# A change to a kernel

A Trainium2 kernel in raw Bass. Each change is traced through the code before it is run; then its result is given, and at the end why.

## The inputs

From the reference program:

~~~python
kernel_name = 'mk_adaln_d1_jaxref_r8_2db6c0'
_drawn_inputs = setup_inputs
def setup_inputs(seed: int=0):
    np.random.seed(seed)
    _w = jnp.asarray
    def _L0_attn_setup():
        import jax, jax.numpy as jnp
        import numpy as np
        BH = 32
        BW = 32
        key = jax.random.key(seed)
        k1, k2, k3, k4 = jax.random.split(key, 4)
        B, S, K, N = (2, 256, 512, 512)
        data = jax.random.normal(k1, (B, S, K), dtype=jnp.float32)
        weight = jax.random.normal(k2, (N, K), dtype=jnp.float32) * 0.02
        bias = jax.random.normal(k3, (N,), dtype=jnp.float32) * 0.02
        Nb, Kb = (N // BH, K // BW)
        block_on = jax.random.uniform(k4, (Nb, Kb)) < 0.3
        mask = jnp.repeat(jnp.repeat(block_on, BH, axis=0), BW, axis=1).astype(jnp.int32)
        return {'data': data, 'mask': mask, 'weight': weight, 'bias': bias}
    _L0_attn_in = _L0_attn_setup()
    def _L0_ffn_setup():
        import jax, jax.numpy as jnp
        import numpy as np
        DIM = 512
        HID = 1376
        R = 16
        SCALING = 32.0 / 16.0
        def _lora_linear(x, w, a, b):
            base = jnp.einsum('bsd,od->bso', x, w)
            low = jnp.einsum('bsr,or->bso', jnp.einsum('bsd,rd->bsr', x, a), b)
            return base + low * SCALING
        key = jax.random.key(seed)
        ks = jax.random.split(key, 10)
        s_in = 1.0 / np.sqrt(DIM)
        s_hid = 1.0 / np.sqrt(HID)
        return {'x': jax.random.normal(ks[0], (4, 256, DIM), jnp.float32), 'w1': jax.random.normal(ks[1], (HID, DIM), jnp.float32) * s_in, 'w3': jax.random.normal(ks[2], (HID, DIM), jnp.float32) * s_in, 'w2': jax.random.normal(ks[3], (DIM, HID), jnp.float32) * s_hid, 'lora_A1': jax.random.normal(ks[4], (R, DIM), jnp.float32) * s_in, 'lora_B1': jax.random.normal(ks[5], (HID, R), jnp.float32) * 0.02, 'lora_A3': jax.random.normal(ks[6], (R, DIM), jnp.float32) * s_in, 'lora_B3': jax.random.normal(ks[7], (HID, R), jnp.float32) * 0.02, 'lora_A2': jax.random.normal(ks[8], (R, HID), jnp.float32) * s_hid, 'lora_B2': jax.random.normal(ks[9], (DIM, R), jnp.float32) * 0.02}
    _L0_ffn_in = _L0_ffn_setup()
    _L0_c = _w((lambda *s: np.random.randn(*s).astype(np.float32) * 0.05)(2, 512))
    _L0_wmod = _w((lambda *s: np.random.randn(*s).astype(np.float32) * 0.05)(512, 6 * 512) * 512 ** (-0.5))
    _d = {'L0_attn_data': _L0_attn_in['data'], 'L0_attn_mask': _L0_attn_in['mask'], 'L0_attn_weight': _L0_attn_in['weight'], 'L0_attn_bias': _L0_attn_in['bias'], 'L0_ffn_w1': _L0_ffn_in['w1'], 'L0_ffn_w3': _L0_ffn_in['w3'], 'L0_ffn_w2': _L0_ffn_in['w2'], 'L0_ffn_lora_A1': _L0_ffn_in['lora_A1'], 'L0_ffn_lora_B1': _L0_ffn_in['lora_B1'], 'L0_ffn_lora_A3': _L0_ffn_in['lora_A3'], 'L0_ffn_lora_B3': _L0_ffn_in['lora_B3'], 'L0_ffn_lora_A2': _L0_ffn_in['lora_A2'], 'L0_ffn_lora_B2': _L0_ffn_in['lora_B2'], 'L0_c': _L0_c, 'L0_wmod': _L0_wmod}
    _x0 = _d['L0_attn_data']
    _d['L0_attn_data'] = jax.random.normal(jax.random.fold_in(jax.random.key(seed), 1), (2, 512, 512), dtype=_x0.dtype)
    del _x0
    return _d
def setup_inputs(seed=0):
    import zlib
    import numpy as np
    out = dict(_drawn_inputs(seed))
    spreads = {}
    factors = {'L0_attn_bias': 8.0}
    for name, (base, spread) in spreads.items():
        noise = np.random.default_rng([zlib.crc32(name.encode()), seed]).standard_normal(out[name].shape)
        drawn = base * np.exp(spread * noise) if base else spread * noise
        out[name] = jnp.asarray(drawn.astype(out[name].dtype))
    for name, factor in factors.items():
        out[name] = (out[name] * factor).astype(out[name].dtype)
    return out
~~~

## The kernel

This version passes the check below. Parts that the changes do not touch are left out, as marked.

~~~python
from contextlib import ExitStack
import numpy as np
import concourse.bass as bass
from concourse import mybir
P = 128
ALU = mybir.AluOpType
ACT = mybir.ActivationFunctionType
AX = mybir.AxisListType
F32 = mybir.dt.float32
F32R = mybir.dt.float32r
I32 = mybir.dt.int32
B, S, D, HID, R = 2, 512, 512, 1376, 16
BLOCK = 32
SCALING = 32.0 / 16.0
EPS = 1e-05
GATE_MIN = 0.25
KT = D // P
T = S // P
TILES = B * T
NORMS = 2 * TILES
HT = -(-HID // P)
WIDTH = [min(P, HID - j * P) for j in range(HT)]
NB = D // BLOCK
HALF = D // 2
SLOTS = 4
EARLY_TILES = 2
WARM_MATMULS = 26
RANKS = 4 * R
QUAD = 32
SHIFT_A, SCALE_A, GATE_A, SHIFT_F, SCALE_F, GATE_F = range(6)
# ... lines 31 to 34 left out
LORA_COLS = LORA_A2 + A2_COLS
LORA_EARLY = 3
LORA_CUTS = [(LORA_B13, LORA_B13 + 2 * P), (LORA_A13, LORA_A2 + P), (LORA_B2, LORA_B13),
             (LORA_B13 + 2 * P, LORA_A13), (LORA_A2 + P, LORA_COLS)]
LORA_A = (1, 4)
LORA_RAW = sum(hi - lo for lo, hi in LORA_CUTS[0:LORA_EARLY])
BLOCK_ONES, KEEP_B, KEEP_A = 0, P, P + 1
HALF_ON = P + 2
IDENT = P + 4
MOD_C = IDENT + P
CONST_COLS = MOD_C + B * KT
PASSES = [(0, 0), (1, 0), (0, 1), (1, 1)]
CHUNKS = 12
LOW_DVE = (8, 9, 10, 11)
X1_POOL = (0, 1, 2, 4, 5, 6, 7)
X2_POOL = (0, 1, 2, T, T + 2)
STEP_TURN = {3: 0, 4: 1, 5: 2, 6: 3}
MERGES = [("merge", r) for r in range(3 * HT)]
FIRST_MERGES = 2
FILL_TURN, FILL_COLS, FILL_H = 3, 3, 2
def side_jobs():
    jobs = [MERGES[2]]
    for s in range(HT):
        jobs += MERGES[3 * (s + 1):3 * (s + 2)]
        if s in STEP_TURN:
            jobs.append(("turn", STEP_TURN[s]))
    return jobs
SIDE_JOBS = side_jobs()
SIDE = {job: n for n, job in enumerate(SIDE_JOBS)}
def build(nc, x, mask, weight, bias, ffn, lora, wmod, consts, out):
# ... lines 65 to 67 left out
    with ExitStack() as ctx:
        def sb(name, shape, dt=F32, at=ctx):
            return at.enter_context(nc.sbuf_tensor(name, shape, dt))
        def sem(name):
            return ctx.enter_context(nc.semaphore(name))
# ... lines 73 to 84 left out
        shift = sb("shift", [P, 2, KT, B])
        one_plus = sb("one_plus", [P, 2, KT, B])
# ... lines 87 to 92 left out
        def weight_tiles(js, at):
            for j in js:
                up_hi.append(sb(f"w13_hi{j}", [P, KT, 2, WIDTH[j]], F32R, at))
                up_lo.append(sb(f"w13_lo{j}", [P, KT, 2, WIDTH[j]], F32R, at))
                down_hi.append(sb(f"w2_hi{j}", [P, D], F32R, at))
                down_lo.append(sb(f"w2_lo{j}", [P, D], F32R, at))
# ... lines 99 to 115 left out
            hbuf = sb("hbuf", [P, 2, S], at=early)
# ... lines 117 to 122 left out
        acc = [ctx.enter_context(nc.psum_tensor(f"acc{t}", [P, D], F32)) for t in range(T)]
        up_a = ctx.enter_context(nc.psum_tensor("up_a", [P, S], F32))
        up_b = ctx.enter_context(nc.psum_tensor("up_b", [P, S], F32))
        side = [ctx.enter_context(nc.psum_tensor(f"side{n}", [P, 512], F32)) for n in range(2)]
# ... lines 127 to 132 left out
        wmod_ga_loaded = sem("wmod_ga_loaded")
# ... lines 134 to 156 left out
        cols_ready = sem("cols_ready")
# ... lines 158 to 162 left out
        gate_row_ready = sem("gate_row_ready")
        gate_row_loaded = [sem(f"gate_row_loaded{b}") for b in range(B)]
        stats_ready = sem("stats_ready")
        moments_ready = sem("moments_ready")
        exponent_ready = sem("exponent_ready")
        variance_ready = sem("variance_ready")
        rstd_ready = sem("rstd_ready")
        centre_ready = sem("centre_ready")
        normed = sem("normed")
        normed_by_act = sem("normed_by_act")
        turned = sem("turned")
        h_ready = sem("h_ready")
        high_ready = sem("high_ready")
        low_by_pool = sem("low_by_pool")
        low_by_dve = sem("low_by_dve")
        attn_out = sem("attn_out")
        attn_gated = sem("attn_gated")
        x1_by_pool = sem("x1_by_pool")
        x1_by_dve = sem("x1_by_dve")
        b13_ready = sem("b13_ready")
        merge_out = sem("merge_out")
        merged = sem("merged")
        w_high_ready = sem("w_high_ready")
        w_ready = sem("w_ready")
        h1_out = sem("h1_out")
        silu_ready = sem("silu_ready")
        h3_out = sem("h3_out")
        g_ready = sem("g_ready")
# ... lines 191 to 197 left out
        def f32(ap):
            return ap.bitcast(F32)
        def weight_parts(r):
            j, n = divmod(r, 3)
            if n < 2:
                half = slice(n * KT // 2, (n + 1) * KT // 2)
                src = raw[:, r % SLOTS, 0:KT * WIDTH[j]].rearrange("p (k m n) -> p k m n", k=KT // 2, m=2)
                return src, up_hi[j][:, half], up_lo[j][:, half]
            return raw[0:WIDTH[j], r % SLOTS], down_hi[j][0:WIDTH[j]], down_lo[j][0:WIDTH[j]]
        def lora_place(n):
            start = sum(hi - lo for lo, hi in LORA_CUTS[n // LORA_EARLY * LORA_EARLY:n])
            return lora_raw[:, start:start + LORA_CUTS[n][1] - LORA_CUTS[n][0]]
        front = [up_a, up_b, *side]
        def turn_bank(q):
            i, k = divmod(q, KT)
            return (acc[k], (acc[1], acc[0], acc[2], acc[3])[k], (up_b, up_a, *side)[k])[i]
        def attn_bank(b, t):
            return acc[t] if b else front[t]
        def mask_bank(k):
            return acc[0] if k else side[0]
        def mod_bank(second):
            return up_a if second else up_b
        def merge_bank(r):
            return side[r] if r < FIRST_MERGES else side[SIDE[("merge", r)] % 2]
        def low_done(q):
            by_dve = sum(n in LOW_DVE for n in range(q + 1))
            return (low_by_dve, by_dve) if q in LOW_DVE else (low_by_pool, q + 1 - by_dve)
        def x1_done(n):
            by_pool = sum(m in X1_POOL for m in range(n + 1))
            return (x1_by_pool, by_pool) if n in X1_POOL else (x1_by_dve, n + 1 - by_pool)
        def x2_done(n):
            by_pool = sum(m in X2_POOL for m in range(n + 1))
            return (x2_by_pool, by_pool) if n in X2_POOL else (x2_by_dve, n + 1 - by_pool)
        def gate_rows_out(n):
            return (acc[0][:, P:2 * P], front[1][:, 0:P])[n]
        block = ctx.enter_context(nc.Block())
        @block.sync
        def _(sp):
            def load_x(b):
                for t in range(T):
                    sp.dma_start(xt[:, b, t], x_rows[b, :, t]).then_inc(x_loaded[b][t], 16)
            def load_attention(k):
                sp.dma_start(mask_sb[:, k], mask[:, k]).then_inc(mask_loaded[k], 16)
                sp.dma_start(wa[:, k], weight[:, k]).then_inc(wa_loaded[k], 16)
            def load_lora(n):
                lo, hi = LORA_CUTS[n]
                if n == LORA_EARLY:
                    sp.wait_ge(parts_ready, LORA_EARLY)
                sp.dma_start(lora_place(n), lora[:, lo:hi]).then_inc(lora_loaded[n], 16)
            def load_mod(lo, hi, loaded, ks=slice(0, KT)):
                sp.dma_start(wmod_sb[:, ks, lo * D:hi * D], wmod_rows[:, ks, lo * D:hi * D]).then_inc(loaded, 16)
            load_x(0)
            load_mod(SHIFT_A, GATE_A, wmod_a_loaded[0], slice(0, KT // 2))
            sp.dma_start(mask_sb[:, 0], mask[:, 0]).then_inc(mask_loaded[0], 16)
            load_mod(SHIFT_A, GATE_A, wmod_a_loaded[1], slice(KT // 2, KT))
            sp.dma_start(wa[:, 0], weight[:, 0]).then_inc(wa_loaded[0], 16)
            for k in range(1, KT):
                load_attention(k)
            load_mod(GATE_A, SHIFT_F, wmod_ga_loaded)
            load_x(1)
            load_lora(0)
            load_lora(1)
            load_mod(SHIFT_F, GATE_F, wmod_f_loaded)
            for r in range(3 * HT):
                if r == 2:
                    load_mod(GATE_F, GATE_F + 1, wmod_gf_loaded)
                    load_lora(2)
                elif r == 4:
                    for n in range(LORA_EARLY, len(LORA_CUTS)):
                        load_lora(n)
                if r >= SLOTS:
                    sp.wait_ge(w_ready, r - SLOTS + 1)
                sp.dma_start(raw[:, r % SLOTS], ffn[r]).then_inc(raw_loaded[r % SLOTS], 16)
            for b in range(B):
                sp.wait_ge(*((down_gated, T) if b else (gates_ready, 2)))
                for q in range(KT):
                    row = q * QUAD + b
# ... lines 275 to 282 left out
        def _(pool):
# ... lines 284 to 287 left out
            def root(n, count):
                pool.wait_ge(moments_ready, n + count)
                at = slice(n, n + count)
                nc.gpsimd.tensor_scalar(rstd[:, at], moments[:, at, 1], EPS, None, ALU.add
                                        ).then_inc(variance_ready, count)
                pool.wait_ge(variance_ready, n + count)
                nc.gpsimd.tensor_tensor(rstd[:, at], rstd[:, at], exponent[:, 0:count], ALU.pow
                                        ).then_inc(rstd_ready, count)
            def low(q):
                i, k = divmod(q, KT)
                b, _ = PASSES[i]
                pool.wait_ge(high_ready, q + 1)
                if q < CHUNKS:
                    pool.wait_ge(h_ready, q + 1)
                    src, tile = hbuf[:, q % 2], (slice(None), k)
                else:
                    src = work[:, k].rearrange("p (k s) -> p k s", k=KT)
                    tile = (slice(None), slice(None), slice(k * P, (k + 1) * P))
                nc.gpsimd.tensor_tensor(ht_lo[b][tile], src, f32(ht_hi[b][tile]), ALU.subtract
                                        ).then_inc(low_by_pool, 1)
            def spread(j):
                w = WIDTH[j]
                pool.wait_ge(parts_ready, 1 if j < 2 else len(LORA_CUTS))
                pool.wait_ge(half_on_ready, 1)
                if j:
                    pool.wait_ge(merge_out, 3 * (j - 1) + 2)
                for n in range(2):
                    nc.gpsimd.tensor_scalar(b13[:, n, 0:w],
                                            f32(parts[:, LORA_B13 + j * P:LORA_B13 + j * P + w]),
                                            half_on[:, n:n + 1], None, ALU.mult).then_inc(b13_ready, 1)
            def add_x1(n):
                b, t = divmod(n, T)
                pool.wait_ge(attn_gated, n + 1)
                nc.gpsimd.tensor_tensor(xt[:, b, t], mid[n % T], xt[:, b, t], ALU.add).then_inc(x1_by_pool, 1)
            def add_x2(n):
                b, t = divmod(n, T)
                pool.wait_ge(down_gated, n + 1)
                nc.gpsimd.tensor_tensor(xt[:, b, t], work[:, t], xt[:, b, t], ALU.add).then_inc(x2_by_pool, 1)
            def masked_weight_low(k):
                pool.wait_ge(wa_high_ready, k + 1)
                nc.gpsimd.tensor_tensor(wa_lo[k][:], wa[:, k], f32(wa_hi[k][:]), ALU.subtract).then_inc(wa_ready, 1)
            pool.wait_ge(ones_ready, 1)
            pool.wait_ge(exponent_ready, 1)
            root(0, 2)
            root(2, 2)
            pool.wait_ge(rstd_ready, 2)
            pool.wait_ge(bias_high_ready, 2)
            nc.gpsimd.tensor_tensor(bias_parts[QUAD:QUAD + 1], bias_raw[QUAD:QUAD + 1],
                                    f32(bias_parts[QUAD:QUAD + 1]), ALU.subtract).then_inc(bias_ready, 1)
            pool.wait_ge(bias_ready, 1)
            masked_weight_low(0)
            low(0)
            masked_weight_low(1)
            low(1)
            masked_weight_low(2)
            low(2)
            root(T, 2)
            root(T + 2, 2)
            masked_weight_low(3)
            low(3)
            low(KT)
            low(KT + 1)
            low(KT + 2)
            low(KT + 3)
            add_x1(0)
            add_x1(1)
            add_x1(2)
            root(2 * T, 2)
            root(2 * T + 2, 2)
            spread(0)
            spread(1)
            for n in range(T, TILES):
                if n in X1_POOL:
                    add_x1(n)
            spread(2)
            spread(3)
            root(3 * T, 2)
            root(3 * T + 2, 2)
            spread(4)
            spread(5)
            low(12)
            spread(6)
            low(13)
            spread(7)
            low(14)
            spread(8)
# ... lines 374 to 380 left out
        def _(act):
            act.dma_start(const[:], consts).then_inc(const_loaded, 16)
            for row in range(2):
                act.dma_start(bias_raw[row * QUAD:row * QUAD + 1], bias[row:row + 1]).then_inc(bias_loaded, 16)
            act.wait_ge(const_loaded, 16)
            act.wait_ge(silu_c_cleared, 1)
            nc.scalar.activation(silu_c[:, :, 0:B], const[:, MOD_C:MOD_C + B * KT].rearrange("p (k b) -> p k b", b=B),
                                 ACT.Silu).then_inc(silu_c_ready, 1)
            def bias_high():
                act.wait_ge(bias_loaded, 32)
                act.wait_ge(bias_cleared, 1)
                for row in range(2):
                    at = slice(row * QUAD, row * QUAD + 1)
                    nc.scalar.activation(bias_parts[at], bias_raw[at], ACT.Copy).then_inc(bias_high_ready, 1)
            def mod_evacuate(second):
                act.wait_ge(mod_out, 1 + second)
                nc.scalar.activation(mod_rows[:, second], mod_bank(second)[:, 0:HALF], ACT.Copy
                                     ).then_inc(mod_rows_ready, 1)
            def norm(n):
                i, t = divmod(n, T)
                act.wait_ge(centre_ready, 2 * i + 2)
                if i:
                    act.wait_ge(turned, KT * i)
                nc.scalar.activation(work[:, t], xt[:, PASSES[i][0], t], ACT.Identity, bias=centre[:, n:n + 1],
                                     scale=rstd[:, n:n + 1]).then_inc(normed_by_act, 1)
            def columns_of(q):
                i, k = divmod(q, KT)
                b, second = PASSES[i]
                return shift[:, second, k, b:b + 1], one_plus[:, second, k, b:b + 1]
            def high(q):
                i, k = divmod(q, KT)
                b, second = PASSES[i]
                act.wait_ge(turned, q + 1)
                if second:
                    act.wait_ge(attn_out, T * (b + 1))
                act.wait_ge(cols_ready, 1 + second)
                bias_col, scale = columns_of(q)
                nc.scalar.activation(ht_hi[b][:, k], turn_bank(q)[:], ACT.Identity, bias=bias_col, scale=scale
                                     ).then_inc(high_ready, 1)
            def whole(q):
                act.wait_ge(high_ready, q + 1)
                if q >= 2:
                    act.wait_ge(*low_done(q - 2))
                bias_col, scale = columns_of(q)
                nc.scalar.activation(hbuf[:, q % 2], turn_bank(q)[:], ACT.Identity, bias=bias_col, scale=scale
                                     ).then_inc(h_ready, 1)
            def modulate_tile(t):
                b, second = PASSES[3]
                act.wait_ge(turned, CHUNKS + t + 1)
                act.wait_ge(cols_ready, 2)
                src = side[SIDE[("turn", t)] % 2]
                for k in range(KT):
                    last = nc.scalar.activation(
                        work[:, t, k * P:(k + 1) * P], src[:, k * P:(k + 1) * P], ACT.Identity,
                        bias=shift[:, second, k, b:b + 1], scale=one_plus[:, second, k, b:b + 1])
                last.then_inc(h_ready, 1)
                act.wait_ge(h_ready, CHUNKS + t + 1)
                act.wait_ge(attn_out, TILES)
                nc.scalar.activation(ht_hi[b][:, :, t * P:(t + 1) * P], work[:, t].rearrange("p (k s) -> p k s", k=KT),
                                     ACT.Copy).then_inc(high_ready, 1)
            def weight_high(r):
                act.wait_ge(merged, r + 1)
                src, dst, _ = weight_parts(r)
                nc.scalar.activation(dst, src, ACT.Copy).then_inc(w_high_ready, 1)
            def gate_size(n):
                act.wait_ge(gate_out, n + 1)
                if n:
                    act.wait_ge(gates_ready, 1)
                nc.scalar.activation(gate_abs[:], gate_rows_out(n), ACT.Abs, scale=2.0
                                     ).then_inc(gate_abs_ready, 1)
            def gate_copy(b):
                act.wait_ge(spread_out, b + 1)
                act.wait_ge(block_on_ready, KT)
                nc.scalar.activation(gate_row_a[b], acc[2 + b][:], ACT.Copy).then_inc(gate_row_ready, 1)
            def lora_high(n):
                lo, hi = LORA_CUTS[n]
                act.wait_ge(lora_loaded[n], 16)
                nc.scalar.activation(parts[:, lo:hi], lora_place(n), ACT.Copy).then_inc(parts_high_ready, 1)
            def masked_weight_high(k):
                act.wait_ge(wa_masked, k + 1)
                nc.scalar.activation(wa_hi[k][:], wa[:, k], ACT.Copy).then_inc(wa_high_ready, 1)
            norm(2)
# ... lines 463 to 466 left out
            high(0)
            whole(0)
            masked_weight_high(1)
            high(1)
            whole(1)
            masked_weight_high(2)
            high(2)
            whole(2)
            masked_weight_high(3)
            high(3)
            whole(3)
            gate_size(0)
            norm(T + 2)
            norm(T + 3)
            gate_copy(0)
            gate_copy(1)
            high(4)
            whole(4)
            high(5)
            whole(5)
            high(6)
            whole(6)
            high(7)
            whole(7)
            lora_high(0)
            lora_high(1)
            lora_high(2)
            mod_evacuate(1)
            gate_size(1)
            norm(2 * T)
            norm(2 * T + 1)
            weight_high(0)
            weight_high(1)
            high(8)
            high(9)
            whole(8)
            high(10)
            high(11)
            whole(9)
            whole(10)
            whole(11)
            weight_high(2)
            for n in range(LORA_EARLY, len(LORA_CUTS)):
                lora_high(n)
            for s in range(B * HT):
                w = WIDTH[s % HT]
                more = s + 1 < HT
                act.wait_ge(h1_out, s + 1)
                if s:
                    act.wait_ge(g_low_ready, s)
                nc.scalar.activation(g[0:w], up_a[0:w], ACT.Silu).then_inc(silu_ready, 1)
                if more:
                    weight_high(3 * (s + 1))
                    weight_high(3 * (s + 1) + 1)
                act.wait_ge(g_ready, s + 1)
                nc.scalar.activation(g_hi[s % 2][0:w], g[0:w], ACT.Copy).then_inc(g_high_ready, 1)
                if more:
# ... lines 524 to 527 left out
        def _(dve):
            nc.vector.memset(f32(ht_lo[1][:, 0]), 1.0).then_inc(warm_ready, 1)
            def moment_place(n):
                return {2 * T + 2: 2 * T + 3, 2 * T + 3: 2 * T + 2}.get(n, n)
            def moment(n):
                i, t = divmod(n, T)
                b, second = PASSES[i]
                if second:
                    dve.wait_ge(*x1_done(T * b + t))
                else:
                    dve.wait_ge(x_loaded[b][t], 16)
                at = moment_place(n)
                if at >= 2:
                    dve.wait_ge(moments_ready, at - 1)
                nc.vector.bn_stats(stats[:, at % 2], xt[:, b, t]).then_inc(stats_ready, 1)
                dve.wait_ge(stats_ready, at + 1)
                nc.vector.bn_aggr(moments[:, n], stats[:, at % 2]).then_inc(moments_ready, 1)
            def norm(n):
                i, t = divmod(n, T)
                b, _ = PASSES[i]
                dve.wait_ge(rstd_ready, n + 1)
                if i:
                    dve.wait_ge(turned, KT * i)
                nc.vector.tensor_scalar(work[:, t], xt[:, b, t], moments[:, n, 0:1], rstd[:, n:n + 1],
                                        ALU.subtract, ALU.mult).then_inc(normed, 1)
            def centres(n):
                dve.wait_ge(rstd_ready, n + 2)
                at = slice(n, n + 2)
                nc.vector.scalar_tensor_tensor(centre[:, at], moments[:, at, 0], -1.0, rstd[:, at],
                                               ALU.mult, ALU.mult).then_inc(centre_ready, 2)
            def low(q):
                i, k = divmod(q, KT)
                b, _ = PASSES[i]
                dve.wait_ge(high_ready, q + 1)
                dve.wait_ge(h_ready, q + 1)
                nc.vector.tensor_tensor(ht_lo[b][:, k], hbuf[:, q % 2], f32(ht_hi[b][:, k]), ALU.subtract
                                        ).then_inc(low_by_dve, 1)
            def columns(second):
                dve.wait_ge(cols_out, 1 + second)
                src = up_a[:, second * HALF:(second + 1) * HALF].rearrange("p (c v h b) -> p v h c b", c=2, v=2, h=2)
                nc.vector.tensor_copy(shift[:, second].rearrange("p (h c) b -> p h c b", h=2), src[:, 0, :, :, 0:B])
                nc.vector.tensor_scalar(one_plus[:, second].rearrange("p (h c) b -> p h c b", h=2),
                                        src[:, 1, :, :, 0:B], 1.0, None, ALU.add).then_inc(cols_ready, 1)
            def mask_sum(k):
                dve.wait_ge(mask_loaded[k], 16)
                nc.vector.tensor_reduce(mask_part[:, k * NB:(k + 1) * NB],
                                        mask_sb[:, k].rearrange("p (n c) -> p n c", c=BLOCK),
                                        AX.X, ALU.add).then_inc(mask_summed, 1)
            def mask_weight(k):
                blocks = slice(k * NB, (k + 1) * NB)
                dve.wait_ge(mask_out, k + 1)
                nc.vector.tensor_scalar(block_on[:, blocks], mask_bank(k)[:, blocks], 0.0, None, ALU.is_gt
                                        ).then_inc(block_on_ready, 1)
                dve.wait_ge(block_on_ready, k + 1)
                dve.wait_ge(wa_loaded[k], 16)
                tile = wa[:, k].rearrange("p (n c) -> p n c", c=BLOCK)
                nc.vector.tensor_tensor(tile, tile, block_on[:, blocks].unsqueeze(2).broadcast_to([P, NB, BLOCK]),
                                        ALU.mult).then_inc(wa_masked, 1)
            def gates_of(n):
                dst = (gates_a, gates_f)[n]
                dve.wait_ge(gate_abs_ready, n + 1)
                nc.vector.tensor_scalar(dst[:], gate_rows_out(n), 0.0, -0.5, ALU.is_ge, ALU.add
                                        ).then_inc(gate_sign_ready, 1)
                dve.wait_ge(gate_sign_ready, n + 1)
                nc.vector.scalar_tensor_tensor(dst[:], gate_abs[:], 2 * GATE_MIN, dst[:], ALU.max, ALU.mult
                                               ).then_inc(gates_ready, 1)
            def lora_part(n):
                lo, hi = LORA_CUTS[n]
                keep = KEEP_A if n in LORA_A else KEEP_B
                dve.wait_ge(parts_high_ready, n + 1)
                nc.vector.scalar_tensor_tensor(parts[:, lo:hi], f32(parts[:, lo:hi]), const[:, keep:keep + 1],
                                               lora_place(n), ALU.mult, ALU.add).then_inc(parts_ready, 1)
            def attn_gate(n):
                b, t = divmod(n, T)
                dve.wait_ge(attn_out, n + 1)
                dve.wait_ge(gate_row_ready, b + 1)
                if b:
                    dve.wait_ge(*x1_done(n - T))
                nc.vector.tensor_tensor(mid[n % T], attn_bank(b, t)[:], gate_row_a[b], ALU.mult).then_inc(attn_gated, 1)
            def add_x1(n):
                b, t = divmod(n, T)
                dve.wait_ge(attn_gated, n + 1)
                nc.vector.tensor_tensor(xt[:, b, t], mid[n % T], xt[:, b, t], ALU.add).then_inc(x1_by_dve, 1)
            def merge(r):
                src, _, _ = weight_parts(r)
                rows = WIDTH[r // 3] if r % 3 == 2 else P
                cols = D if r % 3 == 2 else KT * WIDTH[r // 3]
                dve.wait_ge(raw_loaded[r % SLOTS], 16 * (r // SLOTS + 1))
                dve.wait_ge(merge_out, r + 1)
                w = raw[0:rows, r % SLOTS, 0:cols]
                nc.vector.scalar_tensor_tensor(w, merge_bank(r)[0:rows, 0:cols], SCALING, w,
                                               ALU.mult, ALU.add).then_inc(merged, 1)
            def weight_low(r):
                src, high, low_part = weight_parts(r)
                dve.wait_ge(w_high_ready, r + 1)
                nc.vector.tensor_tensor(low_part, src, f32(high), ALU.subtract).then_inc(w_ready, 1)
            def down_end(n):
                b, t = divmod(n, T)
                dve.wait_ge(down_out, n + 1)
                dve.wait_ge(gate_row_loaded[b], 16 * KT)
                if b:
                    dve.wait_ge(*x2_done(n - T))
                nc.vector.tensor_tensor(work[:, t], acc[t][:], gate_row[:], ALU.mult).then_inc(down_gated, 1)
                if n in X2_POOL:
                    return
                dve.wait_ge(down_gated, n + 1)
                nc.vector.tensor_tensor(xt[:, b, t], work[:, t], xt[:, b, t], ALU.add).then_inc(x2_by_dve, 1)
            moment(0)
            moment(1)
            moment(2)
            moment(3)
            dve.wait_ge(const_loaded, 16)
            nc.vector.tensor_copy(half_on[:], const[:, HALF_ON:HALF_ON + 2]).then_inc(half_on_ready, 1)
            norm(0)
            norm(1)
            centres(2)
            mask_sum(0)
            mask_weight(0)
            columns(0)
            mask_sum(1)
            mask_weight(1)
            mask_sum(2)
            mask_weight(2)
            mask_sum(3)
            mask_weight(3)
            gates_of(0)
            moment(4)
            moment(5)
            moment(6)
            moment(7)
            norm(T)
            norm(T + 1)
            centres(T + 2)
            lora_part(0)
            lora_part(1)
            for n in range(T):
                attn_gate(n)
            add_x1(3)
            moment(2 * T)
            moment(2 * T + 1)
            moment(2 * T + 3)
            moment(2 * T + 2)
            centres(2 * T)
            norm(2 * T + 2)
            norm(2 * T + 3)
            columns(1)
            gates_of(1)
            merge(0)
            merge(1)
            weight_low(0)
            weight_low(1)
            lora_part(2)
            for q in range(2 * KT, 3 * KT):
                low(q)
            merge(2)
            for n in range(T, 2 * T):
                attn_gate(n)
            for s in range(B * HT):
                w = WIDTH[s % HT]
                more = s + 1 < HT
                if s + 1 <= HT:
                    weight_low(3 * (s + 1) - 1)
                if more:
                    merge(3 * (s + 1))
                    merge(3 * (s + 1) + 1)
                    weight_low(3 * (s + 1))
                    weight_low(3 * (s + 1) + 1)
                dve.wait_ge(silu_ready, s + 1)
                dve.wait_ge(h3_out, s + 1)
                nc.vector.tensor_tensor(g[0:w], up_b[0:w], g[0:w], ALU.mult).then_inc(g_ready, 1)
                if more:
                    merge(3 * (s + 1) + 2)
# ... lines 700 to 710 left out
                    norm(n)
                    norm(n + 1)
                if s == HT:
                    for n in range(T):
                        down_end(n)
            for n in range(T, TILES):
                down_end(n)
        @block.tensor
        def _(pe):
            def free_side(job):
                n = SIDE[job]
                if n < 2:
                    pe.wait_ge(h_ready, CHUNKS - 1 + n)
                else:
                    kind, index = SIDE_JOBS[n - 2]
                    if kind == "turn":
                        pe.wait_ge(h_ready, CHUNKS + index + 1)
                    else:
                        pe.wait_ge(merged, index + 1)
                return side[n % 2]
            def turn(q):
                i, k = divmod(q, KT)
                pe.wait_ge(normed_by_act, 2 + 2 * i)
                pe.wait_ge(normed, 2 + 2 * i)
                if i == 1:
                    pe.wait_ge(h_ready, (2, 1, 3, 4)[k])
                    if k == 1:
                        pe.wait_ge(gates_ready, 1)
                    elif k > 1:
                        pe.wait_ge(gate_row_ready, k - 1)
                elif i == 2 and k < 2:
                    pe.wait_ge(attn_gated, T)
                    pe.wait_ge(cols_ready, 2)
                    pe.wait_ge(gates_ready, 2)
                elif i == 2:
                    pe.wait_ge(merged, k - 1)
                dst = turn_bank(q)
                for t in range(T):
                    last = nc.tensor.transpose(dst[:, t * P:(t + 1) * P], work[:, t, k * P:(k + 1) * P], ident)
                last.then_inc(turned, 1)
            def turn_tile(t):
                dst = free_side(("turn", t))
                pe.wait_ge(normed, 6 + t + 1)
                for k in range(KT):
                    last = nc.tensor.transpose(dst[:, k * P:(k + 1) * P], work[:, t, k * P:(k + 1) * P], ident)
                last.then_inc(turned, 1)
            def fill(count):
                for _ in range(count):
                    nc.tensor.matmul(side[1][:], ht_lo[1][:, 0, 0:P], ht_lo[1][:, 0], start=True, stop=True)
            def mod_rows_part(second, ks):
                for k in ks:
                    if second:
# ... lines 763 to 770 left out
                if KT - 1 in ks:
                    last.then_inc(mod_out, 1)
            def columns(second):
                pe.wait_ge(mod_rows_ready, 1 + second)
                for c in range(2):
                    at = second * HALF + c * P
                    last = nc.tensor.transpose(up_a[:, at:at + P], mod_rows[:, second, c * P:(c + 1) * P], ident)
                last.then_inc(cols_out, 1)
            def gate_rows(n):
# ... lines 780 to 783 left out
                else:
                    pe.wait_ge(wmod_ga_loaded, 16)
                    pe.wait_ge(block_on_ready, KT)
                for k in range(KT):
# ... lines 788 to 792 left out
            def gate_spread(b):
                pe.wait_ge(gates_ready, 1)
                pe.wait_ge(h_ready, 3 + b)
                for q in range(KT):
                    row = q * QUAD + b
                    last = nc.tensor.matmul(acc[2 + b][:, q * P:(q + 1) * P], ident[:, row:row + 1].broadcast_to([P, P]),
                                            gates_a[:], start=True, stop=True)
                last.then_inc(spread_out, 1)
            def mask_blocks(k):
                blocks = slice(k * NB, (k + 1) * NB)
                pe.wait_ge(mask_summed, k + 1)
                if k:
                    pe.wait_ge(block_on_ready, k)
                    pe.wait_ge(h_ready, 1)
                nc.tensor.matmul(mask_bank(k)[:, blocks], const[:, BLOCK_ONES:BLOCK_ONES + P], mask_part[:, blocks],
                                 start=True, stop=True).then_inc(mask_out, 1)
            def attend_bias(b):
                if b:
                    pe.wait_ge(gate_row_ready, B)
                    pe.wait_ge(h_ready, 2 * KT)
                for t in range(T):
                    nc.tensor.matmul(attn_bank(b, t)[:], ones[:], bias_parts[:], start=True, stop=False)
            def attend(b, k, m):
                if m == 0:
                    pe.wait_ge(high_ready, KT * b + k + 1)
                    if b == 0:
                        pe.wait_ge(wa_high_ready, k + 1)
# ... lines 820 to 822 left out
                else:
                    pe.wait_ge(*low_done(KT * b + k))
                h, w = ((ht_hi, wa_hi), (ht_hi, wa_lo), (ht_lo, wa_hi))[m]
                for t in range(T):
                    nc.tensor.matmul(attn_bank(b, t)[:], h[b][:, k, t * P:(t + 1) * P], w[k][:], start=False, stop=False)
            def attend_last(b):
                k = KT - 1
                pe.wait_ge(high_ready, KT * (b + 1))
                if b == 0:
                    pe.wait_ge(wa_ready, KT)
                pe.wait_ge(*low_done(KT * b + k))
                for t in range(T):
                    tile = slice(t * P, (t + 1) * P)
# ... lines 836 to 840 left out
            def merge(r):
                j, n = divmod(r, 3)
                w = WIDTH[j]
                if r < FIRST_MERGES:
                    pe.wait_ge(attn_gated, T)
                else:
                    free_side(("merge", r))
                dst = merge_bank(r)
                if n < 2:
                    pe.wait_ge(b13_ready, 2 * (j + 1))
                    for k in range(KT // 2):
                        at = LORA_A13 + (n * KT // 2 + k) * P
                        last = nc.tensor.matmul(dst[:, k * 2 * w:(k + 1) * 2 * w], parts[:, at:at + P],
                                                b13[:, :, 0:w], start=True, stop=True)
                else:
                    at, b2 = LORA_A2 + (j // 2) * P, LORA_B2 + j % 2 * D
                    last = nc.tensor.matmul(dst[0:w], parts[:, at:at + w], parts[:, b2:b2 + D], start=True, stop=True)
                last.then_inc(merge_out, 1)
            def up(s, n, dst, signal):
                b, j = divmod(s, HT)
                w = WIDTH[j]
                pe.wait_ge(w_high_ready, 3 * j + 2)
                for m, (w_part, h) in enumerate([(up_hi, ht_hi), (up_lo, ht_hi), (up_hi, ht_lo)]):
                    if m == 1:
                        pe.wait_ge(w_ready, 3 * j + 2)
                    for k in range(KT):
                        if s == 0 and m == 0:
                            pe.wait_ge(high_ready, 2 * KT + k + 1)
                        elif s == 0 and m == 2:
                            pe.wait_ge(*low_done(2 * KT + k))
                        last = nc.tensor.matmul(dst[0:w], w_part[j][:, k, n], h[b][:, k],
                                                start=(m == 0 and k == 0), stop=(m == 2 and k == KT - 1))
                last.then_inc(signal, 1)
            def down(s, t):
# ... lines 875 to 878 left out
                if j == 0:
                    pe.wait_ge(*((down_gated, t + 1) if b else (attn_gated, T + t + 1)))
                hi, lo = (h[s % 2][0:w, t * P:(t + 1) * P] for h in (g_hi, g_lo))
                nc.tensor.matmul(acc[t][:], hi, down_hi[j][0:w], start=(j == 0), stop=False)
# ... lines 883 to 900 left out
            pe.wait_ge(bias_ready, 1)
            pe.wait_ge(cols_ready, 1)
            pe.wait_ge(block_on_ready, 1)
            attend_bias(0)
# ... lines 905 to 939 left out
            turn(8)
            turn(9)
            turn(10)
            turn(11)
            attend_last(1)
            pe.wait_ge(parts_ready, LORA_EARLY)
            merge(2)
            for s in range(B * HT):
                more = s + 1 < HT
                if s == HT:
                    pe.wait_ge(high_ready, CHUNKS + T)
                    pe.wait_ge(low_by_pool, CHUNKS + T - len(LOW_DVE))
                pe.wait_ge(*((silu_ready, s) if s else (h_ready, CHUNKS - 1)))
                up(s, 0, up_a, h1_out)
                if more and s != 1:
                    merge(3 * (s + 1))
                    merge(3 * (s + 1) + 1)
                pe.wait_ge(*((g_ready, s) if s else (h_ready, CHUNKS)))
                up(s, 1, up_b, h3_out)
                if s == 1:
                    pe.wait_ge(parts_ready, len(LORA_CUTS))
                    merge(3 * (s + 1))
                    merge(3 * (s + 1) + 1)
                for t in range(T):
                    if s:
                        down(s - 1, t)
                    if t == 1 and more:
                        merge(3 * (s + 1) + 2)
                if s in STEP_TURN:
                    turn_tile(STEP_TURN[s])
            for t in range(T):
                down(B * HT - 1, t)
def launch_inputs(x, mask, weight, bias, w1, w3, w2, a1, b1, a3, b3, a2, b2, c, wmod):
    def by_feature(m):
        return m.reshape(KT, P, -1).transpose(1, 0, 2)
    ffn = np.zeros((3 * HT, P, D), np.float32)
    for j, w in enumerate(WIDTH):
        both = np.stack([by_feature(up[j * P:j * P + w].T) for up in (w1, w3)], axis=2)
        ffn[3 * j:3 * j + 2, :, 0:KT * w] = both.reshape(P, 2, KT * w).transpose(1, 0, 2)
        ffn[3 * j + 2, 0:w] = w2[:, j * P:j * P + w].T
    def stack(rows):
        return np.tile(rows, (RANKS // R, 1))
# ... lines 982 to 999 left out
    return {
# ... lines 1001 to 1003 left out
        "bias": np.tile(bias, (2, 1)),
# ... lines 1005 to 1009 left out
def kernel(L0_attn_data, L0_attn_mask, L0_attn_weight, L0_attn_bias, L0_ffn_w1, L0_ffn_w3, L0_ffn_w2,
# ... lines 1011 to 1019 left out
    for name, a in launch_inputs(*(np.asarray(g) for g in given)).items():
        a = np.ascontiguousarray(a)
        arrays[f"in_{name}"] = a
        args[name] = nc.dram_tensor(f"in_{name}", a.shape, mybir.dt.from_np(a.dtype), kind="ExternalInput").ap()
    out = nc.dram_tensor("out", (B, S, D), F32, kind="ExternalOutput").ap()
# ... lines 1025 to 1027 left out
~~~

## The check

Each version is built for the chip and then run in the instruction-level simulator with its race detector on. The run must end, and the outputs must be finite and agree with the reference within bounds. A version can fail by a data race, a semaphore race, a deadlock, NaN or inf, wrong values, a read of memory that it has not written, or a refusal by the build. The simulator fills memory that was never written with NaN and refuses most reads of bytes that still belong to an earlier tile.

## Change 1, to the kernel above

~~~diff
--- before.py
+++ after.py
@@ -46,6 +46,7 @@
 PASSES = [(0, 0), (1, 0), (0, 1), (1, 1)]
 CHUNKS = 12
 LOW_DVE = (8, 9, 10, 11)
+WHOLE_DVE = (9, 11)
 X1_POOL = (0, 1, 2, 4, 5, 6, 7)
 X2_POOL = (0, 1, 2, T, T + 2)
 STEP_TURN = {3: 0, 4: 1, 5: 2, 6: 3}
@@ -172,6 +173,7 @@
         normed_by_act = sem("normed_by_act")
         turned = sem("turned")
         h_ready = sem("h_ready")
+        h_by_dve = sem("h_by_dve")
         high_ready = sem("high_ready")
         low_by_pool = sem("low_by_pool")
         low_by_dve = sem("low_by_dve")
@@ -222,6 +224,9 @@
         def low_done(q):
             by_dve = sum(n in LOW_DVE for n in range(q + 1))
             return (low_by_dve, by_dve) if q in LOW_DVE else (low_by_pool, q + 1 - by_dve)
+        def h_done(q):
+            by_dve = sum(n in WHOLE_DVE for n in range(q + 1))
+            return (h_by_dve, by_dve) if q in WHOLE_DVE else (h_ready, q + 1 - by_dve)
         def x1_done(n):
             by_pool = sum(m in X1_POOL for m in range(n + 1))
             return (x1_by_pool, by_pool) if n in X1_POOL else (x1_by_dve, n + 1 - by_pool)
@@ -253,9 +258,9 @@
             sp.dma_start(wa[:, 0], weight[:, 0]).then_inc(wa_loaded[0], 16)
             for k in range(1, KT):
                 load_attention(k)
-            load_mod(GATE_A, SHIFT_F, wmod_ga_loaded)
             load_x(1)
             load_lora(0)
+            load_mod(GATE_A, SHIFT_F, wmod_ga_loaded)
             load_lora(1)
             load_mod(SHIFT_F, GATE_F, wmod_f_loaded)
             for r in range(3 * HT):
@@ -298,7 +303,7 @@
                 b, _ = PASSES[i]
                 pool.wait_ge(high_ready, q + 1)
                 if q < CHUNKS:
-                    pool.wait_ge(h_ready, q + 1)
+                    pool.wait_ge(*h_done(q))
                     src, tile = hbuf[:, q % 2], (slice(None), k)
                 else:
                     src = work[:, k].rearrange("p (k s) -> p k s", k=KT)
@@ -345,6 +350,7 @@
             root(T + 2, 2)
             masked_weight_low(3)
             low(3)
+            spread(0)
             low(KT)
             low(KT + 1)
             low(KT + 2)
@@ -354,7 +360,6 @@
             add_x1(2)
             root(2 * T, 2)
             root(2 * T + 2, 2)
-            spread(0)
             spread(1)
             for n in range(T, TILES):
                 if n in X1_POOL:
@@ -434,7 +439,7 @@
                         work[:, t, k * P:(k + 1) * P], src[:, k * P:(k + 1) * P], ACT.Identity,
                         bias=shift[:, second, k, b:b + 1], scale=one_plus[:, second, k, b:b + 1])
                 last.then_inc(h_ready, 1)
-                act.wait_ge(h_ready, CHUNKS + t + 1)
+                act.wait_ge(*h_done(CHUNKS + t))
                 act.wait_ge(attn_out, TILES)
                 nc.scalar.activation(ht_hi[b][:, :, t * P:(t + 1) * P], work[:, t].rearrange("p (k s) -> p k s", k=KT),
                                      ACT.Copy).then_inc(high_ready, 1)
@@ -476,6 +481,8 @@
             high(3)
             whole(3)
             gate_size(0)
+            lora_high(0)
+            lora_high(1)
             norm(T + 2)
             norm(T + 3)
             gate_copy(0)
@@ -488,8 +495,6 @@
             whole(6)
             high(7)
             whole(7)
-            lora_high(0)
-            lora_high(1)
             lora_high(2)
             mod_evacuate(1)
             gate_size(1)
@@ -498,13 +503,11 @@
             weight_high(0)
             weight_high(1)
             high(8)
+            whole(8)
             high(9)
-            whole(8)
             high(10)
+            whole(10)
             high(11)
-            whole(9)
-            whole(10)
-            whole(11)
             weight_high(2)
             for n in range(LORA_EARLY, len(LORA_CUTS)):
                 lora_high(n)
@@ -559,9 +562,20 @@
                 i, k = divmod(q, KT)
                 b, _ = PASSES[i]
                 dve.wait_ge(high_ready, q + 1)
-                dve.wait_ge(h_ready, q + 1)
+                dve.wait_ge(*h_done(q))
                 nc.vector.tensor_tensor(ht_lo[b][:, k], hbuf[:, q % 2], f32(ht_hi[b][:, k]), ALU.subtract
                                         ).then_inc(low_by_dve, 1)
+            def whole(q):
+                i, k = divmod(q, KT)
+                b, second = PASSES[i]
+                dve.wait_ge(turned, q + 1)
+                dve.wait_ge(cols_ready, 1 + second)
+                if q - 2 in LOW_DVE:
+                    dve.wait_ge(*low_done(q - 2))
+                else:
+                    dve.wait_ge(low_by_pool, q - 1)
+                nc.vector.tensor_scalar(hbuf[:, q % 2], turn_bank(q)[:], one_plus[:, second, k, b:b + 1],
+                                        shift[:, second, k, b:b + 1], ALU.mult, ALU.add).then_inc(h_by_dve, 1)
             def columns(second):
                 dve.wait_ge(cols_out, 1 + second)
                 src = up_a[:, second * HALF:(second + 1) * HALF].rearrange("p (c v h b) -> p v h c b", c=2, v=2, h=2)
@@ -650,11 +664,11 @@
             mask_weight(2)
             mask_sum(3)
             mask_weight(3)
-            gates_of(0)
             moment(4)
             moment(5)
             moment(6)
             moment(7)
+            gates_of(0)
             norm(T)
             norm(T + 1)
             centres(T + 2)
@@ -677,11 +691,17 @@
             weight_low(0)
             weight_low(1)
             lora_part(2)
-            for q in range(2 * KT, 3 * KT):
-                low(q)
+            whole(9)
+            low(8)
+            low(9)
+            whole(11)
+            attn_gate(T)
+            attn_gate(T + 1)
+            low(10)
+            attn_gate(T + 2)
+            low(11)
             merge(2)
-            for n in range(T, 2 * T):
-                attn_gate(n)
+            attn_gate(T + 3)
             for s in range(B * HT):
                 w = WIDTH[s % HT]
                 more = s + 1 < HT
@@ -720,11 +740,11 @@
             def free_side(job):
                 n = SIDE[job]
                 if n < 2:
-                    pe.wait_ge(h_ready, CHUNKS - 1 + n)
+                    pe.wait_ge(*h_done(CHUNKS - 2 + n))
                 else:
                     kind, index = SIDE_JOBS[n - 2]
                     if kind == "turn":
-                        pe.wait_ge(h_ready, CHUNKS + index + 1)
+                        pe.wait_ge(*h_done(CHUNKS + index))
                     else:
                         pe.wait_ge(merged, index + 1)
                 return side[n % 2]
@@ -949,12 +969,12 @@
                 if s == HT:
                     pe.wait_ge(high_ready, CHUNKS + T)
                     pe.wait_ge(low_by_pool, CHUNKS + T - len(LOW_DVE))
-                pe.wait_ge(*((silu_ready, s) if s else (h_ready, CHUNKS - 1)))
+                pe.wait_ge(*((silu_ready, s) if s else h_done(2 * KT + 1)))
                 up(s, 0, up_a, h1_out)
                 if more and s != 1:
                     merge(3 * (s + 1))
                     merge(3 * (s + 1) + 1)
-                pe.wait_ge(*((g_ready, s) if s else (h_ready, CHUNKS)))
+                pe.wait_ge(*((g_ready, s) if s else h_done(2 * KT)))
                 up(s, 1, up_b, h3_out)
                 if s == 1:
                     pe.wait_ge(parts_ready, len(LORA_CUTS))
~~~

### Trace

1. Hunks in order.
- `WHOLE_DVE = (9, 11)`, semaphore `h_by_dve` and helper `h_done` are new.
- SP: `wmod_ga` load moves behind `load_x(1)` and `load_lora(0)`.
- Pool: `low` waits on `h_done(q)`; `spread(0)` moves ahead of `low(KT)`.
- ACT: `modulate_tile` waits on `h_done(CHUNKS + t)`; `lora_high(0)` and `lora_high(1)` move ahead of `norm(T + 2)`; the tail becomes high 8, whole 8, high 9, high 10, whole 10, high 11.
- DVE: `low` uses `h_done`; a new `whole(q)` reads `turn_bank(q)` and writes `hbuf[:, q % 2]`; `gates_of(0)` moves behind moments 4 to 7; whole, low and `attn_gate` are interleaved.
- PE: `free_side` and the first two `up` waits use `h_done`.

2. Semaphore arithmetic. `h_done(8)` is (h_ready, 9), `h_done(9)` is (h_by_dve, 1), `h_done(10)` is (h_ready, 10) and `h_done(11)` is (h_by_dve, 2). ACT issues whole 0 to 8 and 10, so `h_ready` ends at 10 before the tiles. `modulate_tile(0)` waits for 12 + 1 - 2 = 11, its own increment, and t = 3 waits for 14. The counts agree.

3. Does `hbuf` reuse hold? Slot 1: `whole(9)` takes `low_by_pool >= 8`, which is low 0 to 7, so `low(7)` has read the slot. `whole(11)` takes `low_done(9)` = (low_by_dve, 2), after `low(8)` and `low(9)`. Slot 0: ACT `whole(8)` takes `low_done(6)` = (low_by_pool, 7), and `whole(10)` takes (low_by_dve, 1). Each `low` waits for the matching producer, so the slots are ordered.

4. Can the new interleaving deadlock? DVE `whole(9)` needs `turned` 10, from PE `turn(9)`. `low(8)` needs ACT `whole(8)`, which needs only Pool low 6. ACT `whole(10)` needs DVE `low(8)`, already ahead of anything that needs `whole(10)`. DVE `whole(11)` needs `turned` 12; PE `turn(11)` takes `merged >= 2`, and merges 0 and 1 precede it on DVE. `attn_gate(T)` needs `attn_out` 5 from `attend_last(1)`, which follows `turn(11)` and needs `low_done(7)`. `low(10)` and `low(11)` follow with their producers free. No cycle appears in the printed lines.

5. Early LoRA part. ACT `lora_high(0)` waits on `lora_loaded[0]`, a load with no dependence on ACT. DVE `lora_part(0)` follows `centres(T + 2)`, which needs `rstd_ready` 8, and Pool's `root(T + 2, 2)` is ahead of the moved `spread(0)`. `spread(0)` then waits on `parts_ready` 1. DVE's `gates_of(0)` needs `gate_size(0)`, still ahead on ACT of `lora_high(0)`. The chain runs forward. Placement of `parts` and `b13` is in left-out lines and is not guessed at.

6. `gates_of(0)` later. It reads `acc[0][:, P:2 * P]`. PE `turn(5)` overwrites `acc[0]`, and for k == 1 takes `gates_ready` 1. The moments ahead need only `x_loaded[1]`, so this closes.

7. New operand legality. `tensor_scalar` reads fp32 PSUM, writes fp32 SBUF and takes two fp32 [P, 1] scalars. The Trainium skill's VectorE page asks only that two such scalars share a dtype. `shift` and `one_plus` are written in `columns(1)`, and `cols_ready` 2 is waited for.

8. Who else reads the PSUM bank that `whole(9)` reads? `turn_bank(9)` has i = 2, k = 1, so it is `up_a`; `turn_bank(11)` is `side[1]`. ACT's `high(9)` also reads the whole of `up_a`: `nc.scalar.activation(ht_hi[b][:, k], turn_bank(q)[:], ...)`. Formerly both reads were on ACT, and `whole` began with `act.wait_ge(high_ready, q + 1)`. The DVE copy has `turned`, `cols_ready` and a low count, and no `high_ready`.

9. Could another wait order the two reads? `high(9)` takes `turned >= 10`, `attn_out >= 4` and `cols_ready >= 2`. `whole(9)` takes `turned >= 10`, `cols_ready >= 2` and `low_by_pool >= 8`. Neither names a count the other raises. The ACT work ahead of `high(9)` is `whole(8)`, which does not need DVE's `whole(9)`; the DVE work ahead is `lora_part(2)`, which needs only `parts_high_ready` 3, raised before `high(8)`. No path runs either way. For `whole(11)` the chain reaches `low(9)`, which needs `high_ready` 10; `high(11)` follows `whole(10)`, which needs `low(8)`. These leave `high(11)` and `whole(11)` on `side[1]` unordered as well.

10. Does a pair of reads matter? The Trainium skill's PSUM page says that two different engines in one bank and 32-partition quadrant at once raise `PSUM_COLLISION`, ScalarE read against VectorE read included, and that colliding reads return wrong data. Both accesses here span 128 partitions and 512 fp32 columns, the full bank. Overlap in time is plausible: DVE leaves `weight_low(1)`, which waits for ACT's `weight_high(1)`, then does `lora_part(2)`, while ACT does `high(8)` and `whole(8)`, so both come to `up_a` at similar times. The passing `gates_of` has `dve.wait_ge(gate_abs_ready, n + 1)` before its first read of the bank that ACT's `gate_size` reads, so those cross-engine reads are ordered.

11. Is PE's overwrite of `up_a` also exposed? `up(0, 0, up_a)` takes `h_by_dve >= 1` and at k = 0 `high_ready >= 9`, which alone would not cover `high(9)`. `merge(2)` comes earlier on PE, and its `free_side` takes (h_ready, 10), raised by ACT's `whole(10)`, which itself waited for `high_ready` 11. That orders `high(9)` first. `side[1]` is next written by `merge(3)`, after `up(0, 0)` waited for `high_ready` 12 and with `h_done(11)` = (h_by_dve, 2). `side[0]` and `up_b` are covered by `h_done(10)` and `h_done(8)`. The writes are safe.

12. Moved attention gates. `attn_gate(T)` to `attn_gate(T + 3)` keep their order, so `attn_gated` counts hold, and each waits for `x1_done(n - T)` before reusing `mid`.

13. Weighing. Counts, slot reuse and PE overwrites hold. One fault stands: ACT `high(9)` and DVE `whole(9)` on `up_a`, and the same pair for 11 on `side[1]`, are unordered accesses to one PSUM bank. The doubt is whether the detector counts read against read. The forecast is a bank conflict reported as a data race.

Verdict before the run: it fails with a data race (chance of passing: 36 in 100).

### Result

The version failed with a data race.

~~~text
PsumBankConflict: PSUM bank conflict (core 0): Activation READ(up_a) and the earlier DVE READ(up_a) both use PSUM bank 4, partitions 0-31, and nothing orders them: the earlier instruction is DVE instruction #68 and engine Activation is only synchronized with DVE instructions through #64.
Prior Instruction I-830 : DVE TensorScalarPtr wait:S[low_by_pool]>=8 out=[dt.float32@hbuf_set+512:[[1024, 128], [1, 512]]] in=[dt.float32@up_a_set:[[512, 128], [1, 512]], dt.float32@one_plus_set+10:[[16, 128], [1, 1]], dt.float32@shift_set+10:[[16, 128], [1, 1]]] op0=AluOpType.mult reverse0=False op1=AluOpType.add reverse1=False apply_transpose=False is_tensor_scalar_addr=False is_scalar_tensor_tensor=False is_tensor_tensor_scan=False negate_second_output=False  update:S[h_by_dve]++1
Current Instruction I-447 : ACT Activation wait:S[cols_ready]>=2 out=[dt.float32r@ht_hi0_set+512:[[2048, 128], [1, 512]]] in=[dt.float32@up_a_set:[[512, 128], [1, 512]], dt.float32@shift_set+10:[[16, 128], [1, 1]], dt.float32@one_plus_set+10:[[16, 128], [1, 1]], 0] func=ActivationFunctionType.Identity  update:S[high_ready]++1
~~~

## Trying a fix

Steps 8 to 10 found this fault: I-830 is DVE `whole(9)`, and I-447 is ACT `high(9)`, on bank 4, `up_a`. A repair must supply the lost `high_ready` wait; inside DVE `whole` it also covers `whole(11)` with `high(11)` on `side[1]`.

~~~diff
--- before.py
+++ after.py
@@ -570,4 +570,5 @@
                 b, second = PASSES[i]
                 dve.wait_ge(turned, q + 1)
+                dve.wait_ge(high_ready, q + 1)
                 dve.wait_ge(cols_ready, 1 + second)
                 if q - 2 in LOW_DVE:
~~~

`high_ready` 10 and 12 place each DVE read after the ACT read of its bank. The new risk is a cycle: `high(9)` needs ACT `whole(8)`, which needs Pool `low(6)`, and `high(11)` needs `whole(10)`, which needs only DVE `low(8)`, ahead of `whole(11)`. Neither closes one. What remains is a second fault hidden by the first, most likely around the moved LoRA parts or loads, whose placement is in left-out lines. Chance of passing: 85 in 100.

The patched version passed the check.

The run confirms that the added `high_ready` wait cures the fault, on both banks; it was not run on a chip. It gives up the overlap that the rule forbids, and also the freedom for the DVE read to come first. The forecast's "must" is too strong: any wait that orders each pair of reads, in either direction and without a cycle, would meet the rule. The forecast's `whole(10)`, "which needs only DVE `low(8)`", is false: it also waits `high_ready` 11. The forecast's second fault, guessed at left-out lines, did not show. The moved loads and LoRA parts passed only with the rest, not alone.

## Why change 1 failed

The deciding rule is on the Trainium skill's PSUM page: two different engines in one bank and quadrant must be ordered, even read against read. In the first kernel `whole` ran on ACT behind `act.wait_ge(high_ready, q + 1)`, so one engine did both reads. A chip would be harmed where the reads overlap: that page measured ScalarE read with VectorE read raising `PSUM_COLLISION`, with colliding reads mostly returning wrong data.

The trace in hindsight. The forecast before the first run was right. Steps 8 to 10 decided it: the dropped `high_ready` wait, the missing path, then the read-read rule. Step 4 is false in "which needs only Pool low 6": `whole(8)` also waits `high_ready` 9, from ACT's own `high(8)`. Step 6 is false in "need only `x_loaded[1]`": moments 4 to 7 also wait `moments_ready` 3 to 6 and `stats_ready` 5 to 8, all raised by DVE itself. Neither changes an outcome. Step 4's `attn_out` order rests partly on left-out lines of `attend_last`; step 5 leaves `parts` and `b13` placement open. The second pair, 11 on `side[1]`, is real by the code but not in the message; the patched version orders it by the same wait. The result settles step 13's doubt: the checker does object to two reads.

To carry over. When one of two accesses to the same PSUM bank and quadrant moves to another engine, check that a semaphore wait, or a chain of waits, orders them; a ScalarE read and a VectorE read that overlap in time collide too.
